# A change to a kernel

A Trainium2 kernel in raw Bass. Each change is traced through the code before it is run; then its result is given, and at the end why.

## The inputs

From the reference program:

~~~python
kernel_name = 'mk_cond_seq_d4_seqx_r4_3467d0'
~~~

The reference program's inputs, by name, type and shape:

~~~text
x: float32 [16, 256, 256]
cond_256: float32 [16, 64]
L0_cond_attn_gamma_w: float32 [256, 64]
L0_cond_attn_beta_w: float32 [256, 64]
L0_cond_W_q: float32 [256, 256]
L0_cond_W_k: float32 [256, 256]
L0_cond_W_v: float32 [256, 256]
L0_cond_W_o: float32 [256, 256]
L0_cond_attn_alpha_w: float32 [256, 64]
L0_cond_ffn_gamma_w: float32 [256, 64]
L0_cond_ffn_beta_w: float32 [256, 64]
L0_cond_gate_w: float32 [1024, 256]
L0_cond_hidden_w: float32 [1024, 256]
L0_cond_out_w: float32 [256, 1024]
L0_cond_out_b: float32 [256]
L0_cond_ffn_alpha_w: float32 [256, 64]
L1_cond_norm_w: float32 [256, 64]
L1_cond_up_w: float32 [2048, 256]
L1_cond_down_w: float32 [256, 1024]
L2_cond_Wd: float32 [128, 256]
L2_cond_bd: float32 [128]
L2_cond_Wu: float32 [256, 128]
L2_cond_bu: float32 [256]
L2_cond_Wdd: float32 [32768, 64]
L2_cond_bdd: float32 [32768]
L2_cond_Wdu: float32 [32768, 64]
L2_cond_bdu: float32 [32768]
L3_cond_weight: float32 [256]
L3_cond_bias: float32 [256]
L3_cond_lin_w: float32 [256, 64]
L3_cond_lin_b: float32 [256]
~~~

## The kernel

This version passes the check below. Parts that the changes do not touch are left out, as marked.

~~~python
from contextlib import ExitStack
import concourse.bass as bass
from concourse import mybir
F32 = mybir.dt.float32
F32R = mybir.dt.float32r
BF16 = mybir.dt.bfloat16
ALU = mybir.AluOpType
ACT = mybir.ActivationFunctionType
AX_X = mybir.AxisListType.X
P = 128
NB, T, D = 16, 256, 256
C = 64
DC = D // P
# ... lines 14 to 16 left out
F = 1024
FC = F // P
UC = 4
UW = F // UC
# ... lines 21 to 29 left out
class Batch:
    def __init__(self, i, off=0):
        self.i, self.off = i, off
    def of(self, mul, add=0):
        return self.i * mul + (self.off * mul + add)
    def follows(self):
        return not isinstance(self.i, int) or self.i + self.off > 0
class Count:
    def __init__(self, sem, per=1):
        self.sem, self.per = sem, per
# ... lines 40 to 45 left out
def build(nc, xT, condT, w_cond, w_qkvT, w_oT, w_ghT, w_outT, out_b, w_upT, w_downT,
          w_hyper, head_rows, adapt_w, adapt_b, bd, bu, ln_w, ln_b, lin_b, ident_in, out):
    with ExitStack() as ctx:
        def sb(name, shape, dt=F32, stack=ctx):
            return stack.enter_context(nc.sbuf_tensor(name, shape, dt))
        def sem(name, per=1):
            return Count(ctx.enter_context(nc.semaphore(name)), per)
        bank = [ctx.enter_context(nc.psum_tensor(f"bank{i}", [P, 512], F32)) for i in range(8)]
# ... lines 54 to 59 left out
        w_qkv = sb("w_qkv", [P, DC, 3 * D])
        w_o = sb("w_o", [P, DC, D])
        rows_of = sb("rows_of", [P, 2])
        gh_hi = sb("gh_hi", [P, DC, 2 * F], F32R)
        fo_hi = sb("fo_hi", [P, FC, D], F32R)
        with ExitStack() as early:
            w_early = sb("w_early", [P, 2, 2048], stack=early)
        up_hi = sb("up_hi", [P, DC, 2 * F], F32R)
        cond_w = w_early[0:C, 0, :]
        w_down = w_early[:, 1, :]
        with ExitStack() as early:
            w_raw = sb("w_raw", [P, 5, 2048], stack=early)
        gh_lo = sb("gh_lo", [P, DC, 2 * F], F32R)
        fo_lo = sb("fo_lo", [P, FC, D], F32R)
        up_lo = sb("up_lo", [P, DC, 2 * F], F32R)
        down = sb("down", [P, FC, D], BF16)
# ... lines 76 to 115 left out
        with ExitStack() as st:
# ... lines 117 to 123 left out
            w_abs, w_mean, w_rec = (w_stats[:, i:i + 1] for i in range(3))
            ones = sb("ones", [P, P], stack=st)
# ... lines 126 to 145 left out
        raw = [(w_ghT[0:P, :], gh_hi[:, 0, :], gh_lo[:, 0, :]),
               (w_ghT[P:D, :], gh_hi[:, 1, :], gh_lo[:, 1, :]),
# ... lines 148 to 150 left out
               (w_upT[P:D, :], up_hi[:, 1, :], up_lo[:, 1, :])]
        NRAW = len(raw)
# ... lines 153 to 164 left out
        act_u = sb("act_u", [P, TT, F])
# ... lines 166 to 170 left out
        q_int = sb("q_int", [P, F], BF16)
        q_T = sb("q_T", [P, TT, FC, P], BF16)
        mlp_y = sb("mlp_y", [P, TT, D])
# ... lines 174 to 210 left out
        cond_in, cond_late, vec_in, small_in, qkv_in, wo_in = sem("cond_in"), sem("cond_late"), sem("vec_in"), sem("small_in"), sem("qkv_in"), sem("wo_in")
        raw_in = [sem(f"raw_in{i}") for i in range(NRAW)]
        down_in, cond_mm, cond_out, init_dma = sem("down_in"), sem("cond_mm"), sem("cond_out"), sem("init_dma")
        blank, consts, init_dve, init_pool = sem("blank"), sem("consts"), sem("init_dve"), sem("init_pool")
        par_ready = sem("par_ready")
        tanh_act, table, ternary, abs_mm = sem("tanh_act"), sem("table"), sem("ternary"), sem("abs_mm")
        w_hi, w_hi_dve, w_lo = sem("w_hi"), sem("w_hi_dve"), sem("w_lo")
# ... lines 218 to 221 left out
        TABLE = 9 + 3 * DC
# ... lines 223 to 262 left out
        def starts(b):
            return b is not None and not b.follows()
        with nc.Block() as block:
            @block.sync
            def _(sp):
# ... lines 268 to 275 left out
                        hi_value = known(sp, qk_hi.at(b, x + 1))
                        lo_value = known(sp, qk_lo.at(b, x + 1))
                        if b.follows():
                            left_value = known(sp, stack_dma.at(b, 16 * 8, back=1))
                            sp.wait_ge(stack_dma.sem, left_value)
                        sp.wait_ge(qk_hi.sem, hi_value)
                        sp.wait_ge(qk_lo.sem, lo_value)
                        sp.dma_start(dram.rearrange("(t p) l n -> p t (l n)", p=P),
                                     qk_split[:, x].rearrange("p t l n -> p t (l n)").bitcast(F32)).then_inc(qk_dram_w.sem, 16)
                def stack_qk(b):
                    if b.follows():
                        sp.wait_ge(s_mm.sem, s_mm.at(b, back=1))
                    for a in range(2):
                        sp.dma_start(q_stack[64 * a + 63:64 * a + 64, :, :].bitcast(F32), zero_row).then_inc(stack_dma.sem, 16)
                    sp.wait_ge(qk_dram_w.sem, qk_dram_w.at(b))
                    for a in range(2):
                        even = slice(64 * a, 64 * a + 32, 2)
                        odd = slice(64 * a + 1, 64 * a + 32, 2)
                        third = slice(64 * a + 32, 64 * a + 64, 2)
                        for rows_at, part in ((even, 0), (odd, 1), (third, 0)):
                            src = q_dram[:, part].rearrange("(m a r) n -> a r m n", a=2, r=DH)[a]
                            sp.dma_start(q_stack[rows_at].bitcast(F32), src).then_inc(stack_dma.sem, 16)
                    if b.follows():
                        stack_k(sp, stack_dma)
                def load_res(b):
                    if b.follows():
                        res_value = known(sp, x1_dve.at(b, back=1))
                        par_value = known(sp, n2_dve.at(b, back=1))
                        sp.wait_ge(x1_dve.sem, res_value)
                        sp.wait_ge(n2_dve.sem, par_value)
                    sp.dma_start(x_res[:], rows(batch_of(xT, b))).then_inc(x_res_dma.sem, 16)
                    sp.dma_start(par_a2[:].rearrange("p k c -> p (k c)"),
                                 cond_of(b, NEG_ALPHA, F_BETA)).then_inc(x_res_dma.sem, 16)
# ... lines 309 to 315 stand in the diff
                            sp.wait_ge(n3_lo.sem, n3_lo.at(f, back=1))
                        sp.dma_start(par_f[:].rearrange("p k c -> p (k c)"),
                                     cond_of(f, F_ALPHA, L1_SCALE)).then_inc(par_f_dma.sem, 16)
                    if g:
                        if starts(g):
                            for s in range(4):
                                sp.wait_ge(hyper_out[s].sem, 16 * NHY // 4)
                            sp.wait_ge(hyper_mm.sem, NHY)
                        else:
                            adapt_value = known(sp, au_mm.at(g, back=1))
                            par_value = known(sp, x5_pool.at(g, back=1))
                            sp.wait_ge(au_mm.sem, adapt_value)
                            sp.wait_ge(x5_pool.sem, par_value)
                        for c in range(DC):
                            sp.dma_start(adapt[:, c * BN:(c + 1) * BN],
                                         delta_dram[:, bass.ds(bat(g), 1), :][c * P // 4:(c + 1) * P // 4]
                                         .rearrange("m o (q n) -> m (o q) n", n=BN)).then_inc(adapt_dma.sem, 16)
                        sp.dma_start(adapt[:, 256:512],
                                     delta_dram[:, bass.ds(g.of(1, NB), 1), :][0:P // 2]
                                     .rearrange("m o (q n) -> m (o q) n", n=D)).then_inc(adapt_dma.sem, 16)
                        sp.dma_start(par_g[:], cond_of(g, OFFSET, OFFSET))\
                            .then_inc(adapt_dma.sem, 16)
                    if starts(f):
                        for n in range(8, 12):
                            hyper_load(sp, n)
                    if a:
                        row_value = known(sp, max_row.at(a))
                        mm_value = known(sp, max_mm.at(a))
                        sp.wait_ge(max_row.sem, row_value)
                        sp.wait_ge(max_mm.sem, mm_value)
# ... lines 346 to 351 stand in the diff
                        hyper_load(sp, 14)
                        sp.wait_ge(hyper_ev_dve.sem, by_dve(12))
                        hyper_store(sp, 12)
                        hyper_load(sp, 15)
                        sp.wait_ge(hyper_ev_dve.sem, by_dve(13))
                        hyper_store(sp, 13)
                    if nxt:
                        if not starts(a):
                            write_qk(nxt)
                        stack_qk(nxt)
                    if starts(a):
                        sp.wait_ge(hyper_ev_dve.sem, by_dve(2))
                        hyper_store(sp, 2)
                    if g:
                        sp.wait_ge(x5_pool.sem, x5_pool.at(g))
                        sp.dma_start(rows(batch_of(out, g)), xc[:]).then_inc(out_dma.sem, 16)
                def load_adapter(b):
                    sp.wait_ge(au_mm.sem, au_mm.at(b, back=1))
                    sp.wait_ge(x5_pool.sem, x5_pool.at(b, back=1))
                    for c in range(DC):
                        sp.dma_start(adapt[:, c * BN:(c + 1) * BN],
                                     delta_dram[:, bass.ds(bat(b), 1), :][c * P // 4:(c + 1) * P // 4]
                                     .rearrange("m o (q n) -> m (o q) n", n=BN)).then_inc(adapt_dma.sem, 16)
                    sp.dma_start(adapt[:, 256:512],
                                 delta_dram[:, bass.ds(b.of(1, NB), 1), :][0:P // 2]
                                 .rearrange("m o (q n) -> m (o q) n", n=D)).then_inc(adapt_dma.sem, 16)
                    sp.dma_start(par_g[:], cond_of(b, OFFSET, OFFSET))\
                        .then_inc(adapt_dma.sem, 16)
                def drain(f, g):
                    sp.wait_ge(n3_lo.sem, n3_lo.at(f, back=1))
                    sp.dma_start(par_f[:].rearrange("p k c -> p (k c)"),
                                 cond_of(f, F_ALPHA, L1_SCALE)).then_inc(par_f_dma.sem, 16)
                    load_adapter(g)
                    sp.wait_ge(x5_pool.sem, x5_pool.at(g))
                    sp.dma_start(rows(batch_of(out, g)), xc[:]).then_inc(out_dma.sem, 16)
                    load_adapter(f)
                    for t in range(TT):
                        sp.wait_ge(t_out.sem, t + 1)
                        sp.wait_ge(t_out_dve.sem, t + 1)
                        sp.dma_start(rows(batch_of(out, f))[:, :, half(t)], xc[:, :, half(t)]).then_inc(out_dma.sem, 16)
                for c in range(DC):
                    sp.dma_start(x_in[:, c, :], rows(batch_of(xT, Batch(0)))[:, c, :]).then_inc(x_in_dma.sem, 16)
                sp.wait_ge(blank.sem, 1)
                sp.dma_start(cond_t[0:C, 0:NB], condT).then_inc(cond_in.sem, 16)
                sp.dma_start(cond_t[C:P, NB:2 * NB], condT).then_inc(cond_in.sem, 16)
                sp.dma_start(cond_w[:, 0:2 * D], w_cond[:, 0:2 * D]).then_inc(cond_in.sem, 16)
                sp.dma_start(w_qkv[:], w_qkvT.rearrange("(c p) n -> p c n", p=P)).then_inc(qkv_in.sem, 16)
# ... lines 399 to 404 stand in the diff
                sp.wait_ge(init_dve.sem, 4)
                for a in range(2):
                    sp.dma_start(k_stack[64 * a + 63:64 * a + 64].rearrange("r (m a) n -> r a m n", a=2)[:, a].bitcast(F32),
                                 one_row).then_inc(init_dma.sem, 16)
                for dst, src in ((ident, ident_in), (rows_of, head_rows), (bd_c, bd), (bu_c, bu), (adapt_base, adapt_w), (adapt_bias, adapt_b)):
                    sp.dma_start(dst[:], src).then_inc(small_in.sem, 16)
                sp.dma_start(w_o[:], w_oT.rearrange("(c p) n -> p c n", p=P)).then_inc(wo_in.sem, 16)
                sp.wait_ge(init_dma.sem, 32)
                write_qk(Batch(0))
                stack_qk(Batch(0))
                sp.wait_ge(stack_dma.sem, stack_dma.at(Batch(0), 16 * 8))
                sp.wait_ge(first_k_dma.sem, 16 * 6)
                write_qk(Batch(1))
# ... lines 418 to 426 stand in the diff
            def _(pool):
                def layer_out(b):
                    pool.wait_ge(adapt_dma.sem, adapt_dma.at(b))
                    pool.wait_ge(n4_dve.sem, n4_dve.at(b))
                    pool.tensor_tensor(xc[:], xc[:], y4[:].rearrange("p (o t) -> p o t", o=1).broadcast_to([P, DC, T]), ALU.mult)\
                        .then_inc(x5_pool.sem, 1)
                    pool.wait_ge(x5_pool.sem, x5_pool.at(b, 1))
                    pool.tensor_tensor(pool_idle, pool_idle, pool_idle, ALU.mult).then_inc(x5_pool.sem, 1)
                    for c in range(DC):
                        pool.tensor_scalar(xc[:, c, :], xc[:, c, :], neg_w2[:, c:c + 1], par_g[:, c:c + 1], ALU.mult, ALU.add)\
                            .then_inc(x5_pool.sem, 1)
                def sum_a(b):
                    pool.wait_ge(n1_act.sem, n1_act.at(b, 1))
                    pool.tensor_tensor(h1[:, 0, :], h1[:, 0, :], h1[:, 1, :], ALU.add).then_inc(n1_sum.sem, 1)
                def sum_g(b):
                    pool.wait_ge(n3_act.sem, n3_act.at(b, 1))
                    pool.tensor_tensor(sq3[:, 0, :], sq3[:, 0, :], sq3[:, 1, :], ALU.add).then_inc(n3_sum.sem, 1)
                def sum_x(b):
                    pool.wait_ge(x4_dve.sem, x4_dve.at(b))
                    pool.tensor_tensor(adapt_h[:], x3[:, 0, :], x3[:, 1, :], ALU.add).then_inc(n4_sum.sem, 1)
                def sum_square_x(b):
                    pool.wait_ge(n4_act.sem, n4_act.at(b, 1))
                    pool.tensor_tensor(sq4[:, 0, :], sq4[:, 0, :], sq4[:, 1, :], ALU.add).then_inc(n4_sum.sem, 1)
                def low_part(n, quarters=range(4)):
                    _, hi, lo = raw[n]
                    if n == 1:
                        pool.wait_ge(w_hi_dve.sem, 1)
                    else:
                        pool.wait_ge(w_hi.sem, n + 1 if n < 1 else n)
                    for q in quarters:
                        part = slice(512 * q, 512 * (q + 1))
                        pool.tensor_tensor(lo[:, part], w_raw[:, n, part], hi[:, part].bitcast(F32), ALU.subtract)\
                            .then_inc(w_lo.sem, 1)
                def run(a, f, g, nxt):
# ... lines 461 to 473 left out
                    if g:
                        if starts(g):
                            pool.wait_ge(table.sem, TABLE)
# ... lines 477 to 479 left out
                        pool.tensor_tensor(adapt[:], adapt[:], adapt_base[:], ALU.add).then_inc(adapt_w_ready.sem, 1)
# ... lines 481 to 486 left out
                def adapter_weights(b):
                    pool.wait_ge(adapt_dma.sem, adapt_dma.at(b))
                    pool.tensor_tensor(adapt[:], adapt[:], adapt_base[:], ALU.add).then_inc(adapt_w_ready.sem, 1)
# ... lines 490 to 519 left out
            def _(pe):
# ... lines 521 to 533 left out
                def project_qk(b, only=(0, 1), second=False):
# ... lines 535 to 539 left out
                    for x, done in ((0, q_mm), (1, k_mm)):
                        if x not in only:
                            continue
                        for t in range(2):
                            for c in range(DC):
                                mm = pe.matmul(halves(x)[:, t, :], w_qkv[:, c, x * D + t * P:x * D + (t + 1) * P], h1[:, c, :],
                                               start=(c == 0), stop=(c == DC - 1))
                        mm.then_inc(done.sem, 1)
                def project_v(b, t):
# ... lines 549 to 551 left out
                    for c in range(DC):
                        mm = pe.matmul(halves(2)[:, t, :], h1[:, c, t * P:(t + 1) * P], w_qkv[:, c, 2 * D:3 * D],
# ... lines 554 to 612 left out
                def gate(b, c):
# ... lines 614 to 619 left out
                    for x in range(2):
                        n = 0
                        for w, h in ((gh_hi, h2_hi), (gh_lo, h2_hi), (gh_hi, h2_lo)):
                            for d in range(DC):
                                mm = pe.matmul(at[:, x, :], w[:, d, x * F + c * P:x * F + (c + 1) * P], h[:, d, :],
# ... lines 625 to 732 left out
                def run(a, f, g, nxt):
                    if starts(f):
                        pe.wait_ge(abs_mm.sem, 1)
                        pe.wait_ge(ternary.sem, TERNARY)
                        pe.wait_ge(cond_out.sem, 16)
                        pe.wait_ge(w_hi.sem, 1)
                        pe.wait_ge(w_hi_dve.sem, 1)
                        pe.wait_ge(w_lo.sem, 8)
                        pe.wait_ge(small_in.sem, 16 * 6)
                    for c in range(FC + 2):
                        if f and c < FC:
                            gate(f, c)
                        if g and c == 1:
                            q_turn(g, 0)
                        if g and c == 6:
                            q_turn(g, 1)
                        if a and c < FC - 1:
                            for n in maxima(c):
                                max_scores(a, n)
                        if a and c == FC - 1:
                            if starts(a):
                                pe.wait_ge(small_in.sem, 16 * 6)
                            max_turn(a)
                        if nxt and f and c == FC:
                            pe.wait_ge(g_dve.sem, g_dve.at(f, 7))
                            norm_a(nxt, summed=True)
                        if g and c == FC + 1:
                            mlp_down(g, 0)
                        if f and c >= 2:
                            ffn_out(f, c - 2)
                        if a and c == FC - 2:
                            max_scores(a, 15)
                        if starts(a) and c >= FC:
# ... lines 766 to 779 stand in the diff
                    if a:
                        for h in range(3, 5):
                            scores(a, h)
                    for t in range(4):
                        if a:
                            if t == 0:
                                for h in range(5, 8):
# ... lines 787 to 792 stand in the diff
                                    scores(a, h)
                        if starts(a) and t >= 2:
                            hyper_product(t)
                        if starts(f) and t in (1, 2):
                            hyper_product(11 + t)
                        if g and t < 3:
                            (y_turn, adapter_down, adapter_up)[t](g)
                        if a and t == 0:
                            for h in range(8, 12):
                                scores(a, h)
                    if nxt and not starts(a):
                        project_qk(nxt, (0,))
                    if g:
                        ln_mean(g)
                    if starts(f):
                        hyper_product(14)
                    if nxt and not starts(a):
                        project_qk(nxt, (1,))
                    if starts(f):
                        hyper_product(15)
                    if starts(a):
                        hyper_product(4)
                    if a:
                        if starts(a):
                            pe.wait_ge(wo_in.sem, 16)
                        project(a)
                    if f:
                        norm_g(f, g)
                    if g:
                        ln_var(g)
                    if a:
                        norm_f(a)
                    if nxt:
# ... lines 826 to 838 left out
                def tail_down(t):
                    pe.wait_ge(t_qT.sem, t + 1)
                    for c in range(FC):
                        mm = pe.matmul(bank[DOWN[t]][:, 0:D], q_T[:, t, c, :], down[:, c, :], start=(c == 0), stop=(c == FC - 1))
# ... lines 843 to 902 left out
                    tail_adapter_down(f, 1)
                    tail_adapter_up(0)
                    unread(2)
                    tail_adapter_up(1)
                    tail_mean(0)
                    unread(2)
                    tail_mean(1)
                    tail_var(0)
                    unread(4)
                    tail_var(1)
                def unread(n):
                    for _ in range(n):
                        pe.matmul(bank[5][:, 0:P], mean_w[:], mean_w[:], start=True, stop=True)
                def keep_busy(n):
                    for _ in range(n):
                        pe.matmul(bank[2][:, 0:P], mean_w[:], mean_w[:], start=True, stop=True)
                pe.wait_ge(consts.sem, 4)
                keep_busy(6)
                norm_a(Batch(0))
                def cond_products(kinds, to):
                    for m in kinds:
                        for c in range(DC):
                            mm = pe.matmul(to[:, (m * DC + c) * NB:(m * DC + c + 1) * NB],
                                           cond_w[:, m * D + c * P:m * D + (c + 1) * P], cond_t[0:C, 0:NB],
                                           start=True, stop=True)
                    mm.then_inc(cond_mm.sem, 1)
                pe.wait_ge(cond_in.sem, 48)
                cond_products((0, 1), bank[3])
                keep_busy(8)
                pe.wait_ge(qkv_in.sem, 16)
                project_qk(Batch(0))
                project_v(Batch(0), 0)
                project_v(Batch(0), 1)
# ... lines 936 to 941 stand in the diff
            def _(act):
                def square(dst, src, count):
                    act.activation(dst, src, ACT.Square).then_inc(count.sem, 1)
                def guess(y, bank_n, eps, count, b, k):
                    act.activation(y[:], bank[bank_n][:, 0:T], ACT.Ln, bias=eps).then_inc(count.sem, 1)
                    act.wait_ge(count.sem, count.at(b, k))
                    act.activation(y[:], y[:], ACT.Exp, scale=-0.5).then_inc(count.sem, 1)
                def square_a(b, x=x_in):
                    if x is x1:
                        act.wait_ge(x_ahead.sem, 16 * DC)
                    else:
                        act.wait_ge(x_in_dma.sem, x_in_dma.at(b, back=1))
                    act.wait_ge(v_mm.sem, v_mm.at(b, back=1))
                    square(h1[:], x[:], n1_act)
                def guess_a(b):
                    act.wait_ge(n1_pe.sem, n1_pe.at(b))
                    if b.follows():
                        act.wait_ge(n1_dve.sem, n1_dve.at(b, back=1))
                    guess(y1, 4, eps_rms, n1_act, b, 2)
                def split_qk(b, second=False):
                    if second:
                        act.wait_ge(qk_dram_w.sem, qk_dram_w.at(b, back=1))
                    elif b.follows():
                        act.wait_ge(pv_mm.sem, pv_mm.at(b, back=1))
                    for x, done in ((0, q_mm), (1, k_mm)):
                        act.wait_ge(done.sem, done.at(b))
                        act.activation(qk_split[:, x, :, 0, :], halves(x), ACT.Copy).then_inc(qk_hi.sem, 1)
                def copy_v(b):
                    act.wait_ge(v_mm.sem, v_mm.at(b))
                    to = v_aug[:].rearrange("p k h w -> p (k h) w").rearrange("p (c a j) w -> p c a j w", a=2, j=4)
                    at = bank[2][:].rearrange("p (c a j r) -> p c a j r", a=2, j=4, r=DH)
                    for a in range(2):
# ... lines 974 to 979 left out
                def exps(b, h):
# ... lines 981 to 985 left out
                    act.activation(probs[:, h % SLOTS], halves(SCORE_BANKS[h]), ACT.Exp, scale=float(H / D) ** 0.5).then_inc(s_exp.sem, 1)
# ... lines 987 to 1070 left out
                def raw_load(n):
                    src, dst = raw[n][0], w_raw[:, n, :]
                    if len(src.shape) == 3:
                        dst = dst.rearrange("p (c n) -> p c n", n=D)
                    act.dma_start(dst, src).then_inc(raw_in[n].sem, 16)
                def high_part(n):
                    act.wait_ge(raw_in[n].sem, 16)
                    if n >= 3:
                        act.wait_ge(cond_mm.sem, 2)
                        act.wait_ge(ternary.sem, TERNARY)
                    act.activation(raw[n][1], w_raw[:, n, :], ACT.Copy).then_inc(w_hi.sem, 1)
# ... lines 1082 to 1226 left out
            def _(dve):
                def newton(b, y, n, eps, count, k, to=None):
                    v = bank[n][:, 0:T]
                    dve.scalar_tensor_tensor(v, v, eps, y[:], ALU.add, ALU.mult).then_inc(count.sem, 1)
# ... lines 1231 to 1242 left out
                def scaled_a(b):
                    dve.wait_ge(n1_dve.sem, n1_dve.at(b, 4))
                    for c in range(DC):
                        dve.tensor_scalar(h1[:, c, :], h1[:, c, :], par_a1[:, 0, c:c + 1], par_a1[:, 1, c:c + 1],
                                          ALU.mult, ALU.add).then_inc(n1_dve.sem, 1)
# ... lines 1248 to 1252 left out
                def row_max(b, n):
# ... lines 1254 to 1258 left out
                    dve.tensor_reduce(neg_max[:, qt, :, pair:pair + 1].rearrange("p a o -> p (a o)"), halves(n % 3), AX_X, ALU.max,
                                      negate=True).then_inc(max_red.sem, 1)
                def normalise(b, u, between=None):
# ... lines 1262 to 1272 left out
                    dve.scalar_tensor_tensor(den_raw[:], tile[:, 1, :], even, den_raw[:], ALU.mult, ALU.add).then_inc(o_dve.sem, 1)
# ... lines 1274 to 1278 left out
                    dve.scalar_tensor_tensor(num, tile[:, 1, :], odd, num, ALU.mult, ALU.add).then_inc(o_dve.sem, 1)
# ... lines 1280 to 1290 left out
                def residual_1(b, chunks=range(DC)):
# ... lines 1292 to 1294 left out
                    for c in chunks:
                        dve.wait_ge(wo_mm.sem, wo_mm.at(b, c + 1))
                        dve.scalar_tensor_tensor(x1[:, c, :], bank[WO_BANKS[c]][:, 0:T], par_a2[:, 0, c:c + 1], x_res[:, c, :],
                                                 ALU.mult, ALU.add).then_inc(x1_dve.sem, 1)
# ... lines 1299 to 1301 left out
                def scaled_f(b):
                    dve.tensor_tensor(h2[:], x1[:], wide(bank[4][:, 0:T]), ALU.mult).then_inc(n2_dve.sem, 1)
                    dve.wait_ge(n2_dve.sem, n2_dve.at(b, 4))
                    for c in range(DC):
                        dve.tensor_scalar(h2[:, c, :], h2[:, c, :], par_a2[:, 1, c:c + 1], par_a2[:, 2, c:c + 1],
                                          ALU.mult, ALU.add).then_inc(n2_dve.sem, 1)
# ... lines 1308 to 1318 left out
                def residual_2(b):
# ... lines 1320 to 1325 left out
                    for c in range(DC):
                        dve.scalar_tensor_tensor(x2_new[:, c, :], halves(3)[:, c, :], par_f[:, 0, c:c + 1], x1[:, c, :],
                                                 ALU.mult, ALU.add).then_inc(x2_dve.sem, 1)
                def norm_g(b, at=7):
                    v = bank[at][:, 0:TT]
                    dve.wait_ge(n3_act.sem, n3_act.at(b))
                    dve.scalar_tensor_tensor(v, v, EPS_RMS, y3[:], ALU.add, ALU.mult).then_inc(n3_dve.sem, 1)
# ... lines 1333 to 1352 left out
                def quantise_max(b, t):
                    dve.wait_ge(u_dve.sem, u_dve.at(b, UC * t + UC))
                    m = slice(t, t + 1)
                    dve.tensor_reduce(q_max[:, m], act_u[:, t], AX_X, ALU.max, apply_absolute_value=True).then_inc(q_dve.sem, 1)
# ... lines 1357 to 1368 left out
                def quantise_round(b, t):
                    m, k = slice(t, t + 1), 7 * t
                    dve.wait_ge(q_dve.sem, q_dve.at(b, k + 5))
                    dve.tensor_scalar(act_u[:, t], act_u[:, t], q_scale[:, m], MAGIC, ALU.mult, ALU.add).then_inc(q_dve.sem, 1)
# ... lines 1373 to 1389 left out
                        dve.wait_ge(yT_mm.sem, yT_mm.at(b, back=1))
                    for t in range(TT):
                        dve.tensor_scalar(mlp_y[:, t, :], halves(7)[:, t, :], q_back[:, t:t + 1], None, ALU.mult)\
                            .then_inc(y_dve.sem, 1)
                def residual_3(b):
                    dve.wait_ge(yT_mm.sem, yT_mm.at(b))
                    dve.wait_ge(x2_cp.sem, x2_cp.at(b))
                    if b.follows():
                        dve.wait_ge(n4_dve.sem, n4_dve.at(b, 2, back=1))
                    dve.tensor_tensor(x3[:], halves(6), x2[:], ALU.add).then_inc(x3_dve.sem, 1)
                def relu(b):
                    dve.wait_ge(ad_mm.sem, ad_mm.at(b))
                    if b.follows():
                        dve.wait_ge(au_mm.sem, au_mm.at(b, back=1))
                    dve.tensor_scalar(adapt_h[:], bank[7][:, 0:T], bd_c[:], 0.0, ALU.add, ALU.max).then_inc(ad_h.sem, 1)
                def residual_4(b):
                    dve.wait_ge(au_mm.sem, au_mm.at(b))
                    for c in range(DC):
                        dve.scalar_tensor_tensor(x3[:, c, :], halves(6)[:, c, :], bu_c[:, c:c + 1], x3[:, c, :], ALU.add, ALU.add)\
                            .then_inc(x4_dve.sem, 1)
                def centre(b):
                    dve.wait_ge(n4_pe.sem, n4_pe.at(b, 1))
                    if b.follows():
                        dve.wait_ge(out_dma.sem, out_dma.at(b, back=1))
                    m = bank[7][:, 0:T]
                    for c in range(DC):
                        dve.tensor_tensor(xc[:, c, :], x3[:, c, :], m, ALU.subtract).then_inc(n4_dve.sem, 1)
                def layer_norm(b):
                    dve.wait_ge(n4_act.sem, n4_act.at(b))
                    newton(b, y4, 6, EPS_LN, n4_dve, 2)
                def hyper_evict(n):
                    dve.wait_ge(hyper_mm.sem, n + 1)
                    if n >= 4:
# ... lines 1423 to 1438 stand in the diff
                    for n in range(4):
                        part = slice(512 * n, 512 * (n + 1))
                        dve.wait_ge(ternary.sem, 4 + 3 * n)
                        dve.tensor_scalar(w_part[:], w_down[:, part], w_rec, MAGIC, ALU.mult, ALU.add).then_inc(ternary.sem, 1)
                        dve.wait_ge(ternary.sem, 5 + 3 * n)
                        dve.tensor_scalar(w_part[:], w_part[:], MAGIC, 1.0, ALU.subtract, ALU.min).then_inc(ternary.sem, 1)
                        dve.wait_ge(ternary.sem, 6 + 3 * n)
                        dve.tensor_scalar(down_all[:, part], w_part[:], -1.0, None, ALU.max).then_inc(ternary.sem, 1)
                def run(a, f, g, nxt):
                    if starts(f):
                        dve.wait_ge(consts.sem, 6)
                        dve.wait_ge(ternary.sem, TERNARY)
                    for c in range(FC):
                        if a and c == FC - 1:
                            row_max(a, 15)
                        if f:
                            gated(f, c)
                        if a and c < FC - 1:
                            for n in maxima(c):
                                row_max(a, n)
                        if g and 1 <= c <= 4:
                            quantise[c - 1](g, 1)
                        if g and c == 2:
                            q_turned(g, 0)
                    if g:
# ... lines 1464 to 1469 stand in the diff
                        scaled_y(g)
                    if nxt and f:
                        scaled_a(nxt)
                    if f:
                        residual_2(f)
                    if g:
                        residual_3(g)
                    if a:
                        normalise(a, 0, g)
                    if starts(a):
                        hyper_evict(2)
                    if starts(f):
                        hyper_evict(12)
                    if a:
                        normalised(a, 0)
                    if starts(f):
                        hyper_evict(13)
                    if g:
                        residual_4(g)
                    if a:
                        normalise(a, 1)
                        normalised(a, 1)
                    if g:
                        centre(g)
                    if nxt and f:
                        low_qk(nxt, (0,))
                    if a:
                        residual_1(a)
                    if nxt and f:
                        low_qk(nxt, (1,))
                    if f:
                        low_g(f)
# ... lines 1502 to 1515 left out
                def tail_part(b, n):
                    t, c = n // UC, n % UC
                    dve.wait_ge(u_dve.sem, u_dve.at(b, n + 1))
                    dve.tensor_reduce(q_part[:, t, c:c + 1], act_u[:, t, c * UW:(c + 1) * UW], AX_X, ALU.max,
                                      apply_absolute_value=True).then_inc(t_part.sem, 1)
                def tail_max(b, t):
                    dve.wait_ge(t_part.sem, UC * (t + 1))
                    dve.tensor_reduce(q_max[:, t:t + 1], q_part[:, t], AX_X, ALU.max).then_inc(q_dve.sem, 1)
                def tail_out(t):
                    dve.wait_ge(t_mul.sem, t + 1)
                    dve.tensor_scalar(xc[:, 1, half(t)], xc[:, 1, half(t)], neg_w2[:, 1:2], par_g[:, 1:2], ALU.mult, ALU.add)\
# ... lines 1527 to 1531 left out
                def tail_y(t):
                    dve.wait_ge(t_down.sem, t + 1)
                    dve.tensor_scalar(mlp_y[:, t, :], bank[DOWN[t]][:, 0:D], q_back[:, t:t + 1], None, ALU.mult).then_inc(t_y.sem, 1)
                def tail_x3(t):
                    dve.wait_ge(t_yT.sem, t + 1)
                    dve.tensor_tensor(x3[:, :, half(t)], bank[TURN[t]][:, 0:D].rearrange("p (c n) -> p c n", n=P),
                                      x2_new[:, :, half(t)], ALU.add).then_inc(t_x3.sem, 1)
                def tail_relu(t):
                    dve.wait_ge(t_ad.sem, t + 1)
                    dve.tensor_scalar(adapt_h[:, half(t)], bank[DOWN[t]][:, 0:P], bd_c[:], 0.0, ALU.add, ALU.max)\
                        .then_inc(t_adh.sem, 1)
                def tail_x4(t):
                    dve.wait_ge(t_au.sem, t + 1)
                    for c in range(DC):
                        dve.scalar_tensor_tensor(x3[:, c, half(t)], bank[TURN[t]][:, c * P:(c + 1) * P], bu_c[:, c:c + 1],
                                                 x3[:, c, half(t)], ALU.add, ALU.add).then_inc(t_x4.sem, 1)
# ... lines 1548 to 1554 left out
                def tail_norm(t):
                    v, y = bank[TURN[t]][:, 0:P], y4[:, half(t)]
                    dve.wait_ge(t_guess.sem, t + 1)
                    dve.scalar_tensor_tensor(v, v, EPS_LN, y, ALU.add, ALU.mult).then_inc(t_newton.sem, 1)
# ... lines 1559 to 1603 left out
                    tail_y(1)
                    tail_x3(0)
                    tail_x3(1)
                    tail_relu(0)
                    tail_relu(1)
                    tail_x4(0)
                    tail_x4(1)
                    tail_centre(g, 0)
                    tail_centre(g, 1)
                    tail_norm(0)
                    tail_out(0)
                    tail_norm(1)
                    tail_out(1)
                dve.memset(cond_t[:], 0.0).then_inc(blank.sem, 1)
                dve.memset(mean_w[:], 1.0 / D).then_inc(consts.sem, 1)
                dve.memset(ones[:], 1.0).then_inc(consts.sem, 1)
                dve.memset(eps_rms, EPS_RMS).then_inc(consts.sem, 1)
                dve.memset(eps_ln, EPS_LN).then_inc(consts.sem, 1)
                dve.memset(q_stack[:].bitcast(F32), 0.0).then_inc(init_dve.sem, 1)
                dve.memset(zero_row, 0.0).then_inc(init_dve.sem, 1)
                dve.memset(one_row, 1.0).then_inc(init_dve.sem, 1)
                dve.memset(v_aug[:], 1.0).then_inc(init_dve.sem, 1)
                dve.wait_ge(consts.sem, 4)
                first = bank[3][:, 0:4 * NB].rearrange("p (m c b) -> p m c b", m=2, c=DC)
                src = bank[5][:, 0:16 * NB].rearrange("p (m c b) -> p m c b", m=8, c=DC)
                norm_a(Batch(0))
                dve.wait_ge(cond_mm.sem, 1)
                dve.tensor_scalar(par[:, A_GAMMA], first[:, 0], -0.5, None, ALU.mult).then_inc(table.sem, 1)
                dve.tensor_copy(par[:, A_BETA], first[:, 1]).then_inc(table.sem, 1)
                dve.wait_ge(table.sem, 2)
                dve.tensor_copy(par_a1[:], par[:, A_GAMMA:A_BETA + 1, :, 0]).then_inc(par_ready.sem, 1)
                dve.wait_ge(par_ready.sem, 1)
                scaled_a(Batch(0))
# ... lines 1637 to 1642 stand in the diff
                dve.wait_ge(vec_in.sem, 64)
                dve.wait_ge(cond_mm.sem, 2)
                dve.wait_ge(tanh_act.sem, DC)
                dve.tensor_scalar(par[:, NEG_ALPHA], src[:, 2], -1.0, None, ALU.mult).then_inc(table.sem, 1)
                dve.tensor_scalar(par[:, F_GAMMA], src[:, 3], -0.5, None, ALU.mult).then_inc(table.sem, 1)
                dve.tensor_copy(par[:, F_BETA], src[:, 4]).then_inc(table.sem, 1)
                dve.tensor_scalar(par[:, L1_SCALE], src[:, 6], 1.0, None, ALU.add).then_inc(table.sem, 1)
                dve.tensor_copy(par[:, F_ALPHA], src[:, 5]).then_inc(table.sem, 1)
                for c in range(DC):
                    dve.tensor_scalar(tanh_t[:, c, :], tanh_t[:, c, :], ln_b_c[:, c:c + 1], ln_w_c[:, c:c + 1],
                                      ALU.add, ALU.mult).then_inc(table.sem, 1)
                dve.wait_ge(table.sem, 7 + DC)
                for c in range(DC):
                    dve.tensor_scalar(par[:, ALPHA_B, c, :], par[:, F_ALPHA, c, :], out_b_c[:, c:c + 1], None,
                                      ALU.mult).then_inc(table.sem, 1)
                    dve.tensor_scalar(par[:, OFFSET, c, :], tanh_t[:, c, :], ln_b_c[:, c:c + 1], None, ALU.add)\
                        .then_inc(table.sem, 1)
                dve.wait_ge(table.sem, 7 + 3 * DC)
                dve.tensor_copy(par_t[:].rearrange("p b k c -> p k c b"), par[:]).then_inc(table.sem, 1)
                dve.wait_ge(small_in.sem, 16 * 6)
                dve.wait_ge(table.sem, TABLE - 1)
                dve.scalar_tensor_tensor(adapt_base[:], adapt_bias[:], 0.1, adapt_base[:], ALU.mult, ALU.add)\
                    .then_inc(table.sem, 1)
                dve.tensor_copy(ident_bf[:], ident[:]).then_inc(consts.sem, 1)
                dve.scalar_tensor_tensor(neg_w2[:], ln_w_c[:], -0.5, ln_w_c[:], ALU.mult, ALU.mult).then_inc(consts.sem, 1)
                low_qk(Batch(1))
                whole(dve, run, drain)
_OUT = (NB, D, T)
def kernel(**inputs):
    import numpy as np
    import concourse.bacc as bacc
    from concourse.bass_utils import run_bass_kernel_spmd
    v = {k: np.asarray(a) for k, a in inputs.items()}
    t = lambda name: v[name].T
    wdd = v["L2_cond_Wdd"].reshape(BN, D, C).transpose(2, 1, 0).reshape(C, D * BN)
    wdu = v["L2_cond_Wdu"].reshape(D, BN, C).transpose(2, 1, 0).reshape(C, D * BN)
    def chunked(a):
        return a.reshape(DC, P, BN).transpose(1, 0, 2).reshape(P, DC * BN)
    arrays = {
# ... lines 1682 to 1687 left out
        "w_oT": t("L0_cond_W_o").reshape(DC, 2, 4, DH, D).transpose(0, 2, 1, 3, 4).reshape(D, D),
# ... lines 1689 to 1693 left out
        "w_downT": t("L1_cond_down_w"),
        "w_hyper": np.concatenate([wdd, wdu], axis=0),
        "adapt_w": np.concatenate([chunked(t("L2_cond_Wd")), t("L2_cond_Wu")], axis=1),
        "adapt_b": np.concatenate([chunked(v["L2_cond_bdd"].reshape(BN, D).T), v["L2_cond_bdu"].reshape(D, BN).T], axis=1),
# ... lines 1698 to 1711 left out
~~~

## The check

Each version is built for the chip and then run in the instruction-level simulator with its race detector on. The run must end, and the outputs must be finite and agree with the reference within bounds. A version can fail by a data race, a semaphore race, a deadlock, NaN or inf, wrong values, a read of memory that it has not written, or a refusal by the build. The simulator fills memory that was never written with NaN and refuses most reads of bytes that still belong to an earlier tile. The race detector takes semaphore waits and drains, with what follows from them, as order. Queue order serves between TensorE's matmuls and transposes, except in the row-tile case below; on another engine it does not order a compute instruction's write after an earlier compute instruction's read, whatever the distance. It also counts as data races, when nothing orders them, two engines on one PSUM bank and 32-partition quadrant, reads included; two matmuls from different row tiles of one tiling mode into one bank and quadrant; and two Pool instructions in which different Q7 cores both read or both write the same 16 partitions, the cores being counted from each operand's start partition. A wait on an engine's compute instruction covers its earlier compute instructions. Most reads of SBUF or PSUM bytes last written under another tensor's name are refused, padding included.

## Change 1, to the kernel above

~~~diff
--- before.py
+++ after.py
@@ -309,7 +309,7 @@
                 def run(a, f, g, nxt):
                     if nxt and not starts(a):
                         load_x(nxt)
-                    if a:
+                    if a and a.follows():
                         load_res(a)
                     if f:
                         if f.follows():
@@ -346,6 +346,9 @@
                         for par in range(2):
                             sp.dma_start(q_stack[64 * par + 63:64 * par + 64, :, :].bitcast(F32),
                                          max_rows[NPAIR * par:NPAIR * (par + 1), :].bitcast(F32)).then_inc(max_dma.sem, 16)
+                    if starts(a):
+                        sp.wait_ge(cond_out.sem, 16)
+                        load_res(a)
                     if starts(f):
                         hyper_load(sp, 12)
                         hyper_load(sp, 13)
@@ -399,6 +402,8 @@
                 for c in range(DC):
                     sp.dma_start(x1[:, c, :], rows(batch_of(xT, Batch(1)))[:, c, :]).then_inc(x_ahead.sem, 16)
                 sp.dma_start(cond_w[:, 2 * D:], w_cond[:, 2 * D:]).then_inc(cond_late.sem, 16)
+                sp.dma_start(w_down.rearrange("p (c n) -> p c n", n=D), w_downT.rearrange("(c p) n -> p c n", p=P))\
+                    .then_inc(down_in.sem, 16)
                 for dst, src in ((ln_w_c[:], ln_w), (lin_b_c, lin_b), (ln_b_c, ln_b), (out_b_c, out_b)):
                     sp.dma_start(dst, src).then_inc(vec_in.sem, 16)
                 sp.wait_ge(init_pool.sem, 2)
@@ -418,9 +423,6 @@
                 sp.wait_ge(table.sem, TABLE - 1)
                 sp.dma_start(cond_dram,
                              par_t[:].rearrange("p b k c -> p b (k c)")).then_inc(cond_out.sem, 16)
-                sp.dma_start(w_down.rearrange("p (c n) -> p c n", n=D), w_downT.rearrange("(c p) n -> p c n", p=P))\
-                    .then_inc(down_in.sem, 16)
-                sp.wait_ge(cond_out.sem, 16)
                 whole(sp, run, drain)
                 sp.wait_ge(out_dma.sem, 16 * (NB + 1))
             @block.gpsimd
@@ -766,14 +768,8 @@
                             hyper_product(c - FC)
                         if starts(f) and c in BESIDE:
                             hyper_product(EARLY + BESIDE.index(c))
-                    if starts(a):
-                        pe.wait_ge(table.sem, TABLE - 1)
-                        pe.wait_ge(ternary.sem, 1)
-                        pe.matmul(bank[5][:, 0:1], ones[:], w_abs, start=True, stop=True).then_inc(abs_mm.sem, 1)
                     if a:
                         for h in range(0, 3):
-                            if starts(a) and h == 2:
-                                pe.wait_ge(ternary.sem, 2)
                             scores(a, h)
                     if g:
                         mlp_down(g, 1)
@@ -787,6 +783,8 @@
                                     scores(a, h, nxt)
                             if t == 2 and f:
                                 pe.wait_ge(x2_dve.sem, x2_dve.at(f))
+                            if starts(a) and t == 2:
+                                pe.wait_ge(ternary.sem, 2)
                             attend(a, t)
                             if t == 1:
                                 for h in range(12, 16):
@@ -936,6 +934,8 @@
                 norm_a(Batch(1))
                 pe.wait_ge(cond_late.sem, 16)
                 cond_products(range(2, 8), bank[5])
+                pe.wait_ge(ternary.sem, 1)
+                pe.matmul(bank[3][:, 511:512], ones[:], w_abs, start=True, stop=True).then_inc(abs_mm.sem, 1)
                 project_qk(Batch(1), second=True)
                 whole(pe, run, drain)
             @block.scalar
@@ -1423,16 +1423,12 @@
                         dve.wait_ge(hyper_out[n % 4].sem, 16 * (n // 4))
                     dve.tensor_scalar(hyper_s[n % 4], bank[6 + n % 2][:], 0.1, None, ALU.mult).then_inc(hyper_ev_dve.sem, 1)
                 def ternary_down():
-                    dve.wait_ge(down_in.sem, 16)
-                    dve.tensor_reduce(w_abs, w_down, AX_X, ALU.add, apply_absolute_value=True).then_inc(ternary.sem, 1)
                     dve.wait_ge(abs_mm.sem, 1)
-                    dve.tensor_scalar(w_mean, bank[5][:, 0:1], 1.0 / (F * D), 1e-5, ALU.mult, ALU.max).then_inc(ternary.sem, 1)
+                    dve.tensor_scalar(w_mean, bank[3][:, 511:512], 1.0 / (F * D), 1e-5, ALU.mult, ALU.max).then_inc(ternary.sem, 1)
                     dve.wait_ge(ternary.sem, 2)
                     dve.reciprocal(w_rec, w_mean).then_inc(ternary.sem, 1)
                     dve.wait_ge(ternary.sem, 3)
                     dve.reciprocal(down_scale[:], w_rec).then_inc(ternary.sem, 1)
-                    dve.wait_ge(raw_in[1].sem, 16)
-                    dve.tensor_copy(raw[1][1], w_raw[:, 1, :]).then_inc(w_hi_dve.sem, 1)
                     w_part = adapt_bias
                     dve.wait_ge(table.sem, TABLE)
                     down_all = down[:].rearrange("p c n -> p (c n)")
@@ -1464,6 +1460,8 @@
                         q_turned(g, 1)
                     if starts(a):
                         ternary_down()
+                        dve.wait_ge(raw_in[1].sem, 16)
+                        dve.tensor_copy(raw[1][1], w_raw[:, 1, :]).then_inc(w_hi_dve.sem, 1)
                     if nxt and f:
                         norm_a(nxt)
                     if g:
@@ -1637,6 +1635,8 @@
                 low_qk(Batch(0))
                 dve.wait_ge(n1_dve.sem, n1_dve.at(Batch(0)))
                 dve.tensor_copy(par_a1[:], par[:, A_GAMMA:A_BETA + 1, :, 1]).then_inc(par_ready.sem, 1)
+                dve.wait_ge(down_in.sem, 16)
+                dve.tensor_reduce(w_abs, w_down, AX_X, ALU.add, apply_absolute_value=True).then_inc(ternary.sem, 1)
                 norm_a(Batch(1), x1)
                 dve.wait_ge(par_ready.sem, 2)
                 scaled_a(Batch(1))
~~~

### Trace

**Step 1. Hunks in order.**
- SP `run`: `load_res(a)` is limited to `a.follows()`. For `starts(a)` it moves behind the `max_dma` transfers, after a `cond_out` wait (x_res, par_a2, cond_dram).
- SP prologue: the `w_down` load (`down_in`) moves up to just after the `cond_late` load. The `cond_out` wait before `whole` goes.
- PE `run`: the table wait, the `ternary` >= 1 wait and the abs matmul into bank 5 go. The `ternary` >= 2 wait moves from score 2 to `attend` t == 2.
- PE prologue: `ternary` >= 1, then the abs matmul into `bank[3][:, 511:512]`.
- DVE `ternary_down`: loses its reduce and the raw[1] copy, and reads bank 3 column 511.
- DVE `run`: the raw[1] copy comes after `ternary_down`.
- DVE prologue: `down_in` wait and reduce into w_abs, before `norm_a(Batch(1), x1)`.

**Step 2. SP, first trip.** With a = Batch(0), f = g = None, `a.follows()` is 0 > 0, false, so `load_res` is skipped. `starts(None)` is False through `b is not None`. After `max_row` and `max_mm`, the code waits `cond_out` >= 16 and loads x_res and par_a2. Each DMA adds 16 to `x_res_dma` once, as before. For Batch(1) and loop batches `follows()` is true, the old place applies, and the new block is skipped. Counts agree.

Does anything needed for `max_row` wait on x_res or par_a2? Their printed readers are `residual_1` and `scaled_f`, which DVE reaches after all maxima and both `normalise` calls. No cycle forms.

**Step 3. cond_dram.** The read in `load_res` comes after the explicit `cond_out` wait. Could another SP read precede it? `load_x(nxt)` needs `not starts(a)`, and par_f and par_g need f or g. Every printed SP read of cond_dram in later trips follows the first trip on the same queue, whose wait already passed. The write-to-read order through DRAM holds by completion, not by queue position.

**Step 4. Memory under par_t.** par_t is read by the `cond_out` DMA and may live in scratch later covered by other tensors. The `max_dma` transfers no longer follow its completion. Could a run(0) writer cover par_t? The allocation lines are left out. What is printed: PE at `starts(f)` waits `abs_mm`, `ternary` TERNARY and `cond_out` 16, so the tensors of the f phase carry their own guard. The scratch group also holds ones and w_stats, and w_stats is alive during run(0)'s `ternary_down`, so its cover belongs to later phases. A small residue of doubt remains on the unseen layout.

**Step 5. w_down's bytes.** w_early is [P, 2, 2048] fp32, 16 KiB a partition, and up_hi takes those bytes after `early` closes. w_down covers the second 8 KiB, cond_w the first. The load now starts in the prologue; cond_w's two loads touch the other row. Who writes up_hi? `high_part(n >= 3)`, after `cond_mm` >= 2 and `ternary` >= TERNARY. The four reads of w_down in the loop of `ternary_down` precede TERNARY = 4 + 12 = 16. Write and read both use the name w_early. There is no overlap.

**Step 6. DVE's early reduce.** SP reaches the `down_in` issue after only the `blank` wait, and `blank` is DVE's first memset. DVE waits `down_in` >= 16, reduces into w_abs, and `ternary` becomes 1. The operands are unchanged and fp32. PE waits `ternary` >= 1 after `cond_products(range(2, 8), bank[5])`.

Is there a cycle? DVE before the reduce needs `low_qk(Batch(0))`, hence PE's `project_qk(Batch(0))` and ACT's split, all issued ahead of PE's new wait. PE before the new wait needs `norm_a(Batch(1))` inputs: squares of x1 by ACT, whose printed waits are `x_ahead` and `v_mm`. None needs DVE's later `norm_a(Batch(1), x1)`. `cond_mm` reaches 2 before PE stops, so ACT's tanh can go on. Both sides progress.

**Step 7. Bank 3 on the write side.** Earlier contents are columns 0 to 63 from kinds 0 and 1, read by the DVE `par[:, A_GAMMA]` and `A_BETA` instructions. Could the abs matmul meet those reads? They stand before the reduce on DVE, and a wait on `ternary` 1 covers earlier DVE instructions. start=True clears bits over the bank, but the earlier groups are single matmuls, so nothing is accumulating. Its right operand has one column, output column 511 fits the 512-column bank, and ones is fp32, set before `consts` 4, which PE awaited.

**Step 8. Bank 3 on the read side.** DVE reads column 511 in run(0), after `abs_mm` >= 1. Until then PE must leave bank 3 alone. `project_qk` uses `halves(0)` and `halves(1)`, maxima `halves(n % 3)`, hyper products banks 6 and 7 (by `bank[6 + n % 2]`).

Do scores or `max_turn` use bank 3? SCORE_BANKS is left out, but the steady trip constrains it: `residual_2` reads `halves(3)`, and PE's `x2_dve` wait stands only at t == 2. `ffn_out` accumulates into that bank from c = 2 to FC + 1 = 9, around `max_turn` at c = 7. All scores 0 to 15 and attends 0 and 1 come before the `x2_dve` wait, so a bank 3 write there would overwrite a sum not yet read. The first bank 3 writer is therefore attend 2, and the new `ternary` >= 2 wait, whose increment is the w_mean read itself, stands directly before it. DVE runs `ternary_down` before `normalise(a, 0)`, so that wait is met.

**Step 9. The removed table wait.** It kept PE off bank 5 while DVE read `src`. Can score 2 now overwrite it? DVE's prologue table reads precede `row_max` in its order. `max_scores` must reuse banks 0 to 2 after `row_max`, and the maxima pass through `max_turn` before the scores; the wait lines inside are left out, yet any wait on `max_red` covers all earlier DVE reads. DVE itself waited `tanh_act`, so ACT's bank 5 reads are covered as well. The moved `ternary` 2 wait protected the bank 5 abs result, which no longer exists.

**Step 10. Ternary counts.** Reduce 1, mean 2, reciprocal 3, scale 4, then waits 4 + 3n: n = 0 gives 4, 5, 6; n = 1 gives 7; n = 3 gives 13, 14, 15 and ends at 16. All increments come from DVE in one order. No value moved.

**Step 11. The raw[1] copy.** Pool's `low_part(1)` waits `w_hi_dve` >= 1, so the overwrite of w_raw row 1 under gh_lo still follows the copy. `ternary_down` depends only on `abs_mm`, `table` and itself, so delaying the copy closes no loop. PE's `w_hi_dve` and `w_lo` waits come at `starts(f)`, the next trip. The neighbours touch w_part and down, not gh_hi.

**Step 12. Weighing.** No fault was found. The riskiest new access is DVE's late read of bank 3 column 511, closed by `pe.wait_ge(ternary.sem, 2)` before attend 2. The remaining risk is the unseen scratch layout around par_t. The forecast is that the version passes.

Verdict before the run: it passes the check (chance of passing: 84 in 100).

### Result

The version passed the check. It also gave the right result on a Trainium2 chip.

## Why change 1 passed

A near version failed with a data race:

~~~text
PsumBankConflict: PSUM bank conflict (core 0): Activation READ(bank5) and the earlier PE WRITE(bank5) both use PSUM bank 5, partitions 0-31, and nothing orders them: the earlier instruction is PE instruction #47 and engine Activation is only synchronized with PE instructions through #46.
Prior Instruction I-765 :  PE Matmult wait:S[ternary]>=1 out=[dt.float32@bank5_set+511:[[512, 128], [1, 1]]] in=[dt.float32@w_stats_set:[[3, 128], [1, 1]], dt.float32@ones_set:[[128, 128], [1, 128]]] start_tensor_calc=True stop_tensor_calc=True tile_size=(128, 128) tile_position=(0, 0)  update:S[abs_mm]++1
[cut]
~~~

From that version to this one:

~~~diff
--- before.py
+++ after.py
@@ -771,6 +771,4 @@
                     if a:
                         for h in range(0, 3):
-                            if starts(a) and h == 2:
-                                pe.wait_ge(ternary.sem, 2)
                             scores(a, h)
                     if g:
@@ -786,4 +784,6 @@
                             if t == 2 and f:
                                 pe.wait_ge(x2_dve.sem, x2_dve.at(f))
+                            if starts(a) and t == 2:
+                                pe.wait_ge(ternary.sem, 2)
                             attend(a, t)
                             if t == 1:
@@ -936,5 +936,5 @@
                 cond_products(range(2, 8), bank[5])
                 pe.wait_ge(ternary.sem, 1)
-                pe.matmul(bank[5][:, 511:512], ones[:], w_abs, start=True, stop=True).then_inc(abs_mm.sem, 1)
+                pe.matmul(bank[3][:, 511:512], ones[:], w_abs, start=True, stop=True).then_inc(abs_mm.sem, 1)
                 project_qk(Batch(1), second=True)
                 whole(pe, run, drain)
@@ -1425,5 +1425,5 @@
                 def ternary_down():
                     dve.wait_ge(abs_mm.sem, 1)
-                    dve.tensor_scalar(w_mean, bank[5][:, 511:512], 1.0 / (F * D), 1e-5, ALU.mult, ALU.max).then_inc(ternary.sem, 1)
+                    dve.tensor_scalar(w_mean, bank[3][:, 511:512], 1.0 / (F * D), 1e-5, ALU.mult, ALU.max).then_inc(ternary.sem, 1)
                     dve.wait_ge(ternary.sem, 2)
                     dve.reciprocal(w_rec, w_mean).then_inc(ternary.sem, 1)
~~~

The risk is where the early abs matmul puts its result. The printed `pe.matmul(bank[3][:, 511:512], ones[:], w_abs, ...)` follows `cond_products(range(2, 8), bank[5])`, whose last matmul raises `cond_mm`.

In the near version it wrote bank 5, column 511. The message says Activation read bank 5 while synchronized with PE only through #46, and the matmul is #47. The reader is likely the tanh work behind `tanh_act`, released by `cond_mm` (its lines are left out). Disjoint columns do not help: the PSUM page and the message apply the rule by bank and quadrant.

In bank 3 the earlier printed readers are the DVE `A_GAMMA` and `A_BETA` instructions. They precede the reduce that raises `ternary` to 1, and PE waits for that. The late DVE read of column 511 raises `ternary` to 2, and PE waits for 2 before `attend(a, 2)`. Scores 0 to 15 and attends 0 and 1 come earlier. That none of them uses bank 3 is inferred from the `x2_dve` wait, since the bank lists are not printed.

In the original kernel `pe.wait_ge(table.sem, TABLE - 1)` came before the bank 5 matmul, and DVE's table work waits `tanh_act`, so that ACT read was ordered.

The trace in hindsight. The forecast was right. Steps 7 and 8 decided it: the DVE reads of bank 3 end before `ternary` 1, and the wait for 2 guards the late read. Recounted: first products fill columns 0 to 63, `ternary` ends at 16, w_early takes 16 KiB a partition, `max_turn` is at c = 7. Step 9 covers ACT's bank 5 reads through `tanh_act`, but the trace never says that nothing would order this reader against the early matmul in bank 5. Step 4 rested on the unseen layout around par_t, step 8 on unseen bank lists, and step 9 on unseen waits in the maxima; the pass settles these for the simulator, and the chip run gave the right result.

To carry over. When a matmul is moved earlier, list every engine that reads its PSUM bank at the new place, whatever the columns, and check that a wait covers each reader; then find the wait that holds off the bank's next writer until the moved result is read.
